# A change to a kernel

A Trainium2 kernel in Tile for eight cores. Each change is traced through the code before it is run; then its result is given, and at the end why.

## The inputs

From the reference program:

~~~python
kernel_name = 'mk_flamingo_gated_d1_seqx_r4_cf25af'
~~~

The reference program's inputs, by name, type and shape, before any split over the cores:

~~~text
x: bfloat16 [16, 512, 256]
ctx_512: bfloat16 [16, 1601, 128]
g_xattn: bfloat16 [1]
g_ffn: bfloat16 [1]
L0_xattn_Wk: bfloat16 [256, 256]
L0_xattn_bk: bfloat16 [256]
L0_xattn_Wq: bfloat16 [256, 256]
L0_xattn_bq: bfloat16 [256]
L0_xattn_Wv: bfloat16 [256, 256]
L0_xattn_bv: bfloat16 [256]
L0_xattn_Wck: bfloat16 [128, 256]
L0_xattn_bck: bfloat16 [256]
L0_xattn_Wcq: bfloat16 [256, 256]
L0_xattn_bcq: bfloat16 [256]
L0_xattn_Wcv: bfloat16 [128, 256]
L0_xattn_bcv: bfloat16 [256]
L0_xattn_Wp: bfloat16 [256, 256]
L0_xattn_bp: bfloat16 [256]
L0_ffn_Wg: bfloat16 [256, 32]
L0_ffn_W1: bfloat16 [32, 256, 128]
L0_ffn_W2: bfloat16 [32, 128, 256]
L0_ffn_W3: bfloat16 [32, 256, 128]
L0_ffn_Ws1: bfloat16 [256, 256]
L0_ffn_Ws2: bfloat16 [256, 256]
L0_ffn_Ws3: bfloat16 [256, 256]
~~~

## The kernel

This version passes the check below.

~~~python
import concourse.bass as bass
import concourse.tile as tile
from concourse import mybir
from concourse.masks import make_identity
from concourse.kernels.custom_comms.mesh import tile_mesh_alltoall_device
F32 = mybir.dt.float32
BF = mybir.dt.bfloat16
I32 = mybir.dt.int32
AF = mybir.ActivationFunctionType
OP = mybir.AluOpType
AX = mybir.AxisListType
PSUM = bass.MemoryType.PSUM
DRAM = bass.MemoryType.DRAM
T, D, NKC, CC, H, E, HID = 512, 256, 1601, 128, 16, 32, 128
NKT = 13
REM = NKC - 12 * 128
BLOCKS = [(0, 0, 256), (0, 256, 256), (1, 0, 256), (1, 256, 128), (1, 384, 128)]
GROUPS = [list(range(8))]
def input_shard_spec():
    return {}
def kernel(tc, ins, outs):
    nc = tc.nc
    V, S, G, PE = nc.vector, nc.scalar, nc.gpsimd, nc.tensor
    out = outs[0]
    pid = nc.partition_id()
    with (
        tc.tile_pool(name="const", bufs=1) as cp,
        tc.tile_pool(name="work", bufs=2) as wk,
        tc.tile_pool(name="probs", bufs=6) as pp,
        tc.tile_pool(name="dram", bufs=2, space=DRAM) as dp,
        tc.tile_pool(name="psS", bufs=2, space=PSUM) as psS,
        tc.tile_pool(name="psA", bufs=1, space=PSUM) as psA,
        tc.tile_pool(name="psY", bufs=1, space=PSUM) as psY,
        tc.tile_pool(name="psM", bufs=2, space=PSUM) as psM,
    ):
        def misc(dt=F32):
            return psM.tile([128, 512] if dt == F32 else [128, 1024], dt, name="m", tag="m")
        xt, cx = [], []
        for b in range(2):
            t = cp.tile([128, 4, D], BF, name=f"x{b}")
            xt.append(t)
            c = cp.tile([128, NKT, CC], BF, name=f"ctx{b}")
            V.memset(c[:, 12, :], 0.0)
            cx.append(c)
        def load_batch(b):
            src = ins["x"][bass.ds(pid * 2 + b, 1)].rearrange("o (t p) d -> p (o t) d", p=128)
            nc.sync.dma_start(out=xt[b][:], in_=src)
            cs = ins["ctx_512"][bass.ds(pid * 2 + b, 1)]
            nc.sync.dma_start(out=cx[b][:, 0:12, :], in_=cs[:, 0:1536, :].rearrange("o (t p) d -> p (o t) d", p=128))
            nc.sync.dma_start(out=cx[b][0:REM, 12, :], in_=cs[:, 1536:NKC, :].rearrange("o p d -> p (o d)"))
        wraw = {}
        def load_w(nm, q):
            w = ins["L0_xattn_" + nm]
            t = cp.tile([128, w.shape[0] // 128, D], BF, name=nm + "r")
            q.dma_start(out=t[:], in_=w.rearrange("(p c) f -> p c f", p=128))
            wraw[nm] = t
        for nm in ("Wq", "Wk", "Wv"):
            load_w(nm, S)
        load_batch(0)
        for nm in ("Wcq", "Wck", "Wcv"):
            load_w(nm, S)
        brow = cp.tile([6, D], BF, name="brow")
        for i, nm in enumerate(("bq", "bk", "bcq", "bck", "bv", "bcv")):
            S.dma_start(out=brow[i : i + 1, :], in_=ins["L0_xattn_" + nm].rearrange("(o f) -> o f", o=1))
        wp = cp.tile([128, 4, D], BF, name="wp")
        V.memset(wp[:], 0.0)
        for j in range(4):
            for s_ in range(2):
                nc.sync.dma_start(
                    out=wp[32 * j : 32 * j + 16, s_::2, :],
                    in_=ins["L0_xattn_Wp"].rearrange("(g j s d) f -> j s d g f", g=2, j=4, s=2, d=16)[j, s_],
                )
        bph = cp.tile([1, D], BF, name="bph")
        nc.sync.dma_start(out=bph[:], in_=ins["L0_xattn_bp"].rearrange("(o f) -> o f", o=1))
        V.tensor_scalar(bph[:], bph[:], 0.5, None, op0=OP.mult)
        nc.sync.dma_start(out=wp[16:17, 0, :], in_=bph[:])
        gx = cp.tile([128, 2], BF, name="gx")
        nc.sync.dma_start(out=gx[:, 0:1], in_=ins["g_xattn"].rearrange("(o f) -> o f", o=1).broadcast_to([128, 1]))
        nc.sync.dma_start(out=gx[:, 1:2], in_=ins["g_ffn"].rearrange("(o f) -> o f", o=1).broadcast_to([128, 1]))
        wg = cp.tile([128, 2, E], BF, name="wg")
        nc.sync.dma_start(out=wg[:], in_=ins["L0_ffn_Wg"].rearrange("(p c) e -> p c e", p=128))
        load_batch(1)
        w1 = cp.tile([128, E + 2, 2, HID], BF, name="w1")
        w3 = cp.tile([128, E + 2, 2, HID], BF, name="w3")
        w2 = cp.tile([128, E + 2, D], BF, name="w2")
        for s in range(2):
            nc.sync.dma_start(out=w1[:, E + s], in_=ins["L0_ffn_Ws1"][:, s * 128 : s * 128 + 128].rearrange("(p c) h -> p c h", p=128))
            nc.sync.dma_start(out=w3[:, E + s], in_=ins["L0_ffn_Ws3"][:, s * 128 : s * 128 + 128].rearrange("(p c) h -> p c h", p=128))
            nc.sync.dma_start(out=w2[:, E + s], in_=ins["L0_ffn_Ws2"][s * 128 : s * 128 + 128, :])
        for e0 in range(0, E, 8):
            nc.sync.dma_start(out=w1[:, e0 : e0 + 8].rearrange("p e c h -> p e (c h)"), in_=ins["L0_ffn_W1"][e0 : e0 + 8].rearrange("e (p c) h -> p e (c h)", p=128))
            nc.sync.dma_start(out=w3[:, e0 : e0 + 8].rearrange("p e c h -> p e (c h)"), in_=ins["L0_ffn_W3"][e0 : e0 + 8].rearrange("e (p c) h -> p e (c h)", p=128))
            nc.sync.dma_start(out=w2[:, e0 : e0 + 8], in_=ins["L0_ffn_W2"][e0 : e0 + 8].rearrange("e h d -> h e d"))
        ident = cp.tile([128, 128], BF, name="ident")
        make_identity(nc, ident[:])
        tri = cp.tile([128, 2, 128], BF, name="tri")
        G.memset(tri[:], 1.0)
        G.affine_select(out=tri[:], in_=tri[:], pattern=[[0, 2], [1, 128]], compare_op=OP.is_ge, fill=0.0, base=0, channel_multiplier=-1)
        tg = cp.tile([128, 2], F32, name="tg")
        S.activation(tg[:], gx[:], AF.Tanh)
        dsum = cp.tile([128, 64], F32, name="dsum")
        G.memset(dsum[:], 0.0)
        bias = cp.tile([128, 2, 4], F32, name="bias")
        for g in range(2):
            mt = misc(BF)
            PE.transpose(mt[:, 0:6], brow[:, g * 128 : (g + 1) * 128], ident[0:6, 0:6])
            V.tensor_copy(bias[:, g, :], mt[:, 0:4])
        brp = cp.tile([6, 4, 4, 32], BF, name="brp")
        G.memset(brp[:], 0.0)
        for g in range(2):
            for s_ in range(2):
                V.tensor_copy(brp[:, 2 * g + s_, :, 0:16], brow[:].rearrange("p (g j s d) -> p g s j d", g=2, j=4, s=2)[:, g, s_])
        bvs = cp.tile([128, 4], F32, name="bvs")
        for g in range(4):
            mt = misc(BF)
            PE.transpose(mt[:, 0:6], brp[:, g].rearrange("p j d -> p (j d)"), ident[0:6, 0:6])
            tb = wk.tile([128, 2], F32, name="tb")
            V.tensor_copy(tb[:], mt[:, 4:6])
            V.tensor_add(bvs[:, g : g + 1], tb[:, 0:1], tb[:, 1:2])
        half = cp.tile([128, 2], F32, name="half")
        hr = cp.tile([128, 4, 2, 16], BF, name="hr")
        G.memset(hr[:], 0.0)
        G.memset(hr[:, :, 0, :], 1.0)
        mt = misc(BF)
        PE.transpose(mt[:, 0:128], hr[:].rearrange("p j s d -> p (j s d)"), ident[:])
        V.tensor_copy(half[:, 0:1], mt[:, 0:1])
        V.tensor_scalar(half[:, 1:2], half[:, 0:1], -1.0, 1.0, op0=OP.mult, op1=OP.add)
        def rsqrt(var, n, nm):
            v = wk.tile([128, n], F32, name="rsv" + nm)
            V.tensor_scalar(v[:], var, 1e-5, None, op0=OP.add)
            ti = wk.tile([128, n], I32, name="rsi" + nm)
            V.tensor_scalar(ti[:], v[:].bitcast(I32), 1, None, op0=OP.logical_shift_right)
            y = wk.tile([128, n], F32, name="rsy" + nm)
            V.tensor_scalar(y[:].bitcast(I32), ti[:], -1.0, float(0x5F3759DF), op0=OP.mult, op1=OP.add)
            a = wk.tile([128, n], F32, name="rsa" + nm)
            for _ in range(4):
                V.tensor_tensor(a[:], y[:], y[:], op=OP.mult)
                V.tensor_tensor(a[:], a[:], v[:], op=OP.mult)
                V.tensor_scalar(a[:], a[:], -0.5, 1.5, op0=OP.mult, op1=OP.add)
                V.tensor_tensor(y[:], y[:], a[:], op=OP.mult)
            return y
        def layernorm(src, n, nm):
            mv = wk.tile([128, n, 2], F32, name="mv" + nm)
            for t in range(n):
                st = wk.tile([128, 6], F32, name="st" + nm)
                V.bn_stats(st[:], src(t))
                V.bn_aggr(mv[:, t, :], st[:])
            r = rsqrt(mv[:, :, 1], n, nm)
            xn = wk.tile([128, n, D], BF, name="xn" + nm, bufs=1)
            for t in range(n):
                V.tensor_scalar(xn[:, t, :], src(t), mv[:, t, 0:1], r[:, t : t + 1], op0=OP.subtract, op1=OP.mult)
            return xn
        kT, kcT, vS, vC, qT, qcT = {}, {}, {}, {}, {}, {}
        va_ready = {}
        def project(b):
            xn = layernorm(lambda t: xt[b][:, t, :], 4, "a")
            xT = wk.tile([128, 2, T], BF, name="xT", bufs=1)
            mt = misc(BF)
            mv_ = mt[:].rearrange("p (c t) -> p c t", c=2)
            for t in range(4):
                for c in range(2):
                    PE.transpose(mv_[:, c, t * 128 : (t + 1) * 128], xn[:, t, :].rearrange("p (d c) -> p c d", c=2)[:, c, :], ident[:])
            V.tensor_copy(xT[:], mv_)
            kT[b] = cp.tile([128, 2, T], BF, name=f"kT{b}")
            qT[b] = cp.tile([128, 4, T], BF, name=f"qT{b}")
            qcT[b] = cp.tile([128, 4, T], BF, name=f"qcT{b}")
            kcT[b] = cp.tile([128, 2, NKT * 128], BF, name=f"kcT{b}")
            vS[b] = cp.tile([128, 4 * H * 17 + 16], BF, name=f"vS{b}")
            vC[b] = cp.tile([128, NKT * H * 17 + 16], BF, name=f"vC{b}")
            vs_ = vS[b][:, 0 : 4 * H * 17].rearrange("p (t h d) -> p t h d", t=4, h=H)
            vc_ = vC[b][:, 0 : NKT * H * 17].rearrange("p (t h d) -> p t h d", t=NKT, h=H)
            G.memset(vS[b][:, 4 * H * 17 :], 0.0)
            G.memset(vC[b][:, NKT * H * 17 :], 0.0)
            G.memset(vs_[:, :, :, 16:17], 1.0)
            G.memset(vc_[:, 0:12, :, 16:17], 1.0)
            G.memset(vc_[:, 12, :, 16:17], 0.0)
            G.memset(vc_[0:REM, 12, :, 16:17], 1.0)
            def proj(nm, g):
                mt = misc()
                for c in range(2):
                    PE.matmul(mt[:], wraw[nm][:, c, g * 128 : (g + 1) * 128], xT[:, c, :], start=(c == 0), stop=(c == 1))
                return mt
            def qp(dst, nm, bi, g):
                mt = proj(nm, g)
                for s_ in range(2):
                    V.tensor_scalar(dst[:, 2 * g + s_, :], mt[:], bias[:, g, bi : bi + 1], half[:, s_ : s_ + 1], op0=OP.add, op1=OP.mult)
            def kp(g):
                mt = proj("Wk", g)
                V.tensor_scalar(kT[b][:, g, :], mt[:], bias[:, g, 1:2], None, op0=OP.add)
            def vproj():
                for t2 in range(2):
                    mt = misc()
                    for t in range(2):
                        for c in range(2):
                            PE.matmul(mt[:, t * 256 : t * 256 + 256], xT[:, c, (t2 * 2 + t) * 128 : (t2 * 2 + t + 1) * 128], wraw["Wv"][:, c, :], start=(c == 0), stop=(c == 1))
                    V.tensor_copy(vs_[:, t2 * 2 : t2 * 2 + 2, :, 0:16].rearrange("p t h d -> p (t h) d"), mt[:].rearrange("p (th d) -> p th d", d=16))
            qp(qT[b], "Wq", 0, 0)
            kp(0)
            vproj()
            ctxT = wk.tile([128, NKT * 128], BF, name="ctxT", bufs=1)
            for k0 in range(0, NKT, 8):
                n = min(8, NKT - k0)
                mt = misc(BF)
                for k in range(n):
                    PE.transpose(mt[:, k * 128 : (k + 1) * 128], cx[b][:, k0 + k, :], ident[:])
                V.tensor_copy(ctxT[:, k0 * 128 : (k0 + n) * 128], mt[:, 0 : n * 128])
            def kc(g):
                for k0 in range(0, NKT * 128, 512):
                    n = min(512, NKT * 128 - k0)
                    mt = misc()
                    PE.matmul(mt[:, 0:n], wraw["Wck"][:, 0, g * 128 : (g + 1) * 128], ctxT[:, k0 : k0 + n], start=True, stop=True)
                    V.tensor_scalar(kcT[b][:, g, k0 : k0 + n], mt[:, 0:n], bias[:, g, 3:4], None, op0=OP.add)
            qp(qcT[b], "Wcq", 2, 0)
            kc(0)
            for k0 in range(0, NKT, 2):
                n = min(2, NKT - k0)
                mt = misc()
                for k in range(n):
                    PE.matmul(mt[:, k * 256 : k * 256 + 256], ctxT[:, (k0 + k) * 128 : (k0 + k + 1) * 128], wraw["Wcv"][:, 0, :], start=True, stop=True)
                V.tensor_copy(vc_[:, k0 : k0 + n, :, 0:16].rearrange("p t h d -> p (t h) d"), mt[:, 0 : n * 256].rearrange("p (th d) -> p th d", d=16))
            qp(qT[b], "Wq", 0, 1)
            kp(1)
            qp(qcT[b], "Wcq", 2, 1)
            kc(1)
        dcol = [0]
        def attention(b, q0, Q):
            yT = wk.tile([128, 4, Q], BF, name=f"yT{Q}", bufs=1)
            for g in range(4):
                acc = psA.tile([128, 2, 256], F32, name="acc")
                for sc in range(2):
                    segs = []
                    if sc == 0:
                        for kt in range((q0 + Q) // 128):
                            lo = max(0, kt * 128 - q0)
                            segs.append((kt, lo, Q - lo, kt * 128 >= q0))
                    else:
                        segs = [(kt, 0, Q, False) for kt in range(NKT)]
                    steps, cur, w = [], [], 0
                    for s in segs:
                        if w + s[2] > 512:
                            steps.append(cur)
                            cur, w = [], 0
                        cur.append((s, w))
                        w += s[2]
                    steps.append(cur)
                    kk, qq, vv = (kT, qT, vS) if sc == 0 else (kcT, qcT, vC)
                    for st in steps:
                        W = st[-1][1] + st[-1][0][2]
                        for hp in range(2):
                            s_ps = psS.tile([128, 2, 512], F32, name="S")
                            for (kt, lo, wd, dg), off in st:
                                for jj in range(2):
                                    r = 32 * (hp * 2 + jj)
                                    PE.matmul(s_ps[:, jj, off : off + wd], kk[b][r : r + 32, g // 2, kt * 128 : (kt + 1) * 128], qq[b][r : r + 32, g, q0 + lo : q0 + lo + wd], start=True, stop=True)
                            P = pp.tile([128, 2, 512], BF, name="P")
                            S.activation(P[:, :, 0:W], s_ps[:, :, 0:W], AF.Exp, scale=0.25)
                            for (kt, lo, wd, dg), off in st:
                                if dg:
                                    G.tensor_tensor(P[:, :, off : off + 128], P[:, :, off : off + 128], tri[:], op=OP.mult)
                            for (kt, lo, wd, dg), off in st:
                                for jj in range(2):
                                    j = hp * 2 + jj
                                    vo = (kt * H + 8 * (g // 2) + 2 * j + g % 2) * 17
                                    PE.matmul(acc[32 * j : 32 * j + 32, sc, lo : lo + wd], vv[b][:, vo : vo + 32], P[:, jj, off : off + wd], start=(kt == segs[0][0]), stop=(kt == segs[-1][0]))
                sh = wk.tile([128, 2, 256], F32, name="sh", bufs=1)
                V.stream_shuffle(sh[:, :, 0:Q], acc[:, :, 0:Q], [16] * 32)
                rc = wk.tile([128, 2, 256], F32, name="rc", bufs=1)
                V.reciprocal(rc[:, :, 0:Q], sh[:, :, 0:Q])
                ty = wk.tile([128, 2, 256], F32, name="ty", bufs=1)
                V.tensor_tensor(ty[:, :, 0:Q], acc[:, :, 0:Q], rc[:, :, 0:Q], op=OP.mult)
                V.scalar_tensor_tensor(yT[:, g, :], ty[:, 0, 0:Q], bvs[:, g : g + 1], ty[:, 1, 0:Q], op0=OP.add, op1=OP.add)
                V.tensor_reduce(dsum[:, dcol[0] : dcol[0] + 1], sh[:, :, 0:Q], axis=AX.XY, op=OP.add)
                V.tensor_reduce(dsum[:, dcol[0] + 1 : dcol[0] + 2], rc[:, :, 0:Q], axis=AX.XY, op=OP.add)
                dcol[0] += 2
            return yT
        sndt = cp.tile([128, 8 * 512], BF, name="snd")
        G.memset(sndt[:], 0.0)
        macc = cp.tile([128, E], F32, name="macc")
        G.memset(macc[:], 0.0)
        def post(b, q0, Q, yT):
            n = Q // 128
            x2 = wk.tile([128, n, D], F32, name=f"x2_{n}")
            for t in range(n):
                mt = misc()
                for g in range(4):
                    PE.matmul(mt[:, 0:D], yT[:, g, t * 128 : (t + 1) * 128], wp[:, g, :], start=(g == 0), stop=(g == 3))
                V.scalar_tensor_tensor(x2[:, t, :], mt[:, 0:D], tg[:, 0:1], xt[b][:, q0 // 128 + t, :], op0=OP.mult, op1=OP.add)
            xn = layernorm(lambda t: x2[:, t, :], n, f"f{n}")
            xT2 = wk.tile([128, 2, Q], BF, name=f"xT2_{n}")
            mt = misc(BF)
            for t in range(n):
                for c in range(2):
                    PE.transpose(mt[:, c * Q + t * 128 : c * Q + (t + 1) * 128], xn[:, t, :].rearrange("p (d c) -> p c d", c=2)[:, c, :], ident[:])
            V.tensor_copy(xT2[:], mt[:, 0 : 2 * Q].rearrange("p (c q) -> p c q", c=2))
            mt = misc()
            for t in range(n):
                for c in range(2):
                    PE.matmul(mt[:, t * E : (t + 1) * E], xT2[:, c, t * 128 : (t + 1) * 128], wg[:, c, :], start=(c == 0), stop=(c == 1))
            lg = wk.tile([128, n, E], F32, name=f"lg{n}")
            V.tensor_copy(lg[:], mt[:, 0 : n * E].rearrange("p (t e) -> p t e", e=E))
            wT = wk.tile([E, Q], BF, name=f"wT{n}")
            mw = misc(BF)
            for t in range(n):
                mx = wk.tile([128, 8], F32, name="mx")
                V.max(mx[:], lg[:, t, :])
                ng = wk.tile([128, 1], F32, name="ng")
                V.tensor_scalar(ng[:], mx[:, 0:1], -1.0, None, op0=OP.mult)
                ex = wk.tile([128, E], F32, name="ex")
                sm = wk.tile([128, 1], F32, name="sm")
                S.activation(ex[:], lg[:, t, :], AF.Exp, bias=ng[:], accum_out=sm[:])
                V.tensor_copy(mx[:, 4:8], mx[:, 0:1].broadcast_to([128, 4]))
                rp = wk.tile([128, E], F32, name="rp")
                V.match_replace(rp[:], mx[:], lg[:, t, :], 3.0e38)
                mk = wk.tile([128, E], F32, name="mk")
                V.tensor_tensor(mk[:], rp[:], lg[:, t, :], op=OP.not_equal)
                G.tensor_tensor(macc[:], macc[:], mk[:], op=OP.add)
                rs = wk.tile([128, 1], F32, name="rs")
                V.reciprocal(rs[:], sm[:])
                wv = wk.tile([128, E], BF, name="wv")
                V.scalar_tensor_tensor(wv[:], ex[:], rs[:], mk[:], op0=OP.mult, op1=OP.mult)
                PE.transpose(mw[0:E, t * 128 : (t + 1) * 128], wv[:], ident[:])
            V.tensor_copy(wT[:], mw[0:E, 0:Q])
            wd = dp.tile([E, Q], BF, name=f"wd{n}")
            nc.sync.dma_start(out=wd[:], in_=wT[:])
            wbt = wk.tile([128, E * 256], BF, name="wb", bufs=1)
            wb = wbt[:, 0 : E * Q].rearrange("p (e q) -> p e q", e=E)
            nc.sync.dma_start(out=wbt[:, 0 : E * Q], in_=wd[:].rearrange("(o e) q -> o (e q)", o=1).broadcast_to([128, E * Q]))
            return x2, xT2, wb
        def ffn(b, q0, Q, x2, xT2, wb):
            n = Q // 128
            y = psY.tile([128, 2, D], F32, name="y")
            order = [E, E + 1] + list(range(E))
            for i, e in enumerate(order):
                h = misc()
                for k, w in enumerate((w1, w3)):
                    for c in range(2):
                        PE.matmul(h[:, k * 256 : k * 256 + Q], w[:, e, c, :], xT2[:, c, :], start=(c == 0), stop=(c == 1))
                th = wk.tile([128, Q], BF, name=f"th{n}", bufs=3)
                S.activation(th[:], h[:, 0:Q], AF.Tanh, scale=0.5)
                u = wk.tile([128, Q], BF, name=f"u{n}", bufs=3)
                V.scalar_tensor_tensor(u[:], th[:], 1.0, h[:, 0:Q], op0=OP.add, op1=OP.mult)
                v = wk.tile([128, Q], BF, name=f"v{n}", bufs=3)
                V.scalar_tensor_tensor(v[:], u[:], 0.5, h[:, 256 : 256 + Q], op0=OP.mult, op1=OP.mult)
                if e < E:
                    gm = wk.tile([128, Q], BF, name=f"g{n}", bufs=3)
                    G.tensor_tensor(gm[:], v[:], wb[:, e, :], op=OP.mult)
                else:
                    gm = v
                for t in range(n):
                    PE.matmul(y[:, t, :], gm[:, t * 128 : (t + 1) * 128], w2[:, e, :], start=(i == 0 and t == 0), stop=(i == E + 1), skip_group_check=True)
            snd = sndt[:, 0 : 8 * n * D].rearrange("p (r f) -> p r f", r=8)
            rcvt = wk.tile([128, 8 * 512], BF, name="rcv", bufs=1)
            rcv = rcvt[:, 0 : 8 * n * D].rearrange("p (r f) -> p r f", r=8)
            V.scalar_tensor_tensor(snd[:, 0, :].rearrange("p (t d) -> p t d", d=D), y[:, 0:n, :], tg[:, 1:2], x2[:], op0=OP.mult, op1=OP.add)
            tile_mesh_alltoall_device(tc, rcv, snd, replica_groups=GROUPS)
            for t in range(n):
                nc.sync.dma_start(
                    out=out.rearrange("(r b) q d -> b q r d", b=2)[b, q0 + t * 128 : q0 + (t + 1) * 128],
                    in_=rcv.rearrange("p r (t d) -> p t r d", d=D)[:, t],
                )
        project(0)
        prev = None
        done_proj1 = False
        for i, blk in enumerate(BLOCKS):
            yT = attention(*blk)
            cur = (blk, post(*blk, yT))
            if i == 0:
                project(1)
            if prev is not None:
                pass
            ffn(*cur[0], *cur[1])
~~~

## The check

Each version is built for the chip and then run in the instruction-level simulator with its race detector on. The run must end, and the outputs must be finite and agree with the reference within bounds. A version can fail by a data race, a semaphore race, a deadlock, NaN or inf, wrong values, a read of memory that it has not written, or a refusal by the build. The simulator fills memory that was never written with NaN and refuses most reads of bytes that still belong to an earlier tile. Tile gives a tile its slot at its first write; tiles of one tag take their slots in the order in which the code first writes them, while other ready work may be reordered; a deadlock over slots is found when the kernel is built.

## Change 1, to the kernel above

~~~diff
--- before.py
+++ after.py
@@ -11,13 +11,26 @@
 AX = mybir.AxisListType
 PSUM = bass.MemoryType.PSUM
 DRAM = bass.MemoryType.DRAM
+ET = mybir.EngineType
 T, D, NKC, CC, H, E, HID = 512, 256, 1601, 128, 16, 32, 128
 NKT = 13
 REM = NKC - 12 * 128
+TINY = 2.0**-43
 BLOCKS = [(0, 0, 256), (0, 256, 256), (1, 0, 256), (1, 256, 128), (1, 384, 128)]
 GROUPS = [list(range(8))]
 def input_shard_spec():
     return {}
+class Unit:
+    def __init__(self, gen, now):
+        self.gen, self.done = gen, False
+        self.now = now
+        self.step(now)
+    def step(self, now):
+        try:
+            self.cost, d = next(self.gen)
+            self.ready = now + d
+        except StopIteration:
+            self.done = True
 def kernel(tc, ins, outs):
     nc = tc.nc
     V, S, G, PE = nc.vector, nc.scalar, nc.gpsimd, nc.tensor
@@ -27,14 +40,20 @@
         tc.tile_pool(name="const", bufs=1) as cp,
         tc.tile_pool(name="work", bufs=2) as wk,
         tc.tile_pool(name="probs", bufs=6) as pp,
-        tc.tile_pool(name="dram", bufs=2, space=DRAM) as dp,
-        tc.tile_pool(name="psS", bufs=2, space=PSUM) as psS,
+        tc.tile_pool(name="dram", bufs=5, space=DRAM) as dp,
+        tc.tile_pool(name="psS", bufs=3, space=PSUM) as psS,
         tc.tile_pool(name="psA", bufs=1, space=PSUM) as psA,
-        tc.tile_pool(name="psY", bufs=1, space=PSUM) as psY,
-        tc.tile_pool(name="psM", bufs=2, space=PSUM) as psM,
+        tc.tile_pool(name="psM", bufs=1, space=PSUM) as psM,
+        tc.manual_schedule(engines={ET.PE, ET.Activation}),
     ):
+        wide = [True, 0]
         def misc(dt=F32):
-            return psM.tile([128, 512] if dt == F32 else [128, 1024], dt, name="m", tag="m")
+            if wide[0]:
+                wide[1] += 1
+                if wide[1] % 4:
+                    t = psS.tile([128, 1024] if dt == F32 else [128, 2048], dt, name="S", tag="S")
+                    return t[:, 0 : 512 if dt == F32 else 1024]
+            return psM.tile([128, 512] if dt == F32 else [128, 1024], dt, name="m", tag="m")[:]
         xt, cx = [], []
         for b in range(2):
             t = cp.tile([128, 4, D], BF, name=f"x{b}")
@@ -62,18 +81,11 @@
         brow = cp.tile([6, D], BF, name="brow")
         for i, nm in enumerate(("bq", "bk", "bcq", "bck", "bv", "bcv")):
             S.dma_start(out=brow[i : i + 1, :], in_=ins["L0_xattn_" + nm].rearrange("(o f) -> o f", o=1))
-        wp = cp.tile([128, 4, D], BF, name="wp")
-        V.memset(wp[:], 0.0)
-        for j in range(4):
-            for s_ in range(2):
-                nc.sync.dma_start(
-                    out=wp[32 * j : 32 * j + 16, s_::2, :],
-                    in_=ins["L0_xattn_Wp"].rearrange("(g j s d) f -> j s d g f", g=2, j=4, s=2, d=16)[j, s_],
-                )
-        bph = cp.tile([1, D], BF, name="bph")
-        nc.sync.dma_start(out=bph[:], in_=ins["L0_xattn_bp"].rearrange("(o f) -> o f", o=1))
-        V.tensor_scalar(bph[:], bph[:], 0.5, None, op0=OP.mult)
-        nc.sync.dma_start(out=wp[16:17, 0, :], in_=bph[:])
+        wp = cp.tile([128, 2, D], BF, name="wp")
+        nc.sync.dma_start(out=wp[:], in_=ins["L0_xattn_Wp"].rearrange("(c p) f -> p c f", p=128))
+        V.tensor_scalar(wp[:], wp[:], TINY, None, op0=OP.mult)
+        bpb = cp.tile([128, D], BF, name="bpb")
+        nc.sync.dma_start(out=bpb[:], in_=ins["L0_xattn_bp"].rearrange("(o f) -> o f", o=1).broadcast_to([128, D]))
         gx = cp.tile([128, 2], BF, name="gx")
         nc.sync.dma_start(out=gx[:, 0:1], in_=ins["g_xattn"].rearrange("(o f) -> o f", o=1).broadcast_to([128, 1]))
         nc.sync.dma_start(out=gx[:, 1:2], in_=ins["g_ffn"].rearrange("(o f) -> o f", o=1).broadcast_to([128, 1]))
@@ -98,25 +110,16 @@
         G.affine_select(out=tri[:], in_=tri[:], pattern=[[0, 2], [1, 128]], compare_op=OP.is_ge, fill=0.0, base=0, channel_multiplier=-1)
         tg = cp.tile([128, 2], F32, name="tg")
         S.activation(tg[:], gx[:], AF.Tanh)
-        dsum = cp.tile([128, 64], F32, name="dsum")
-        G.memset(dsum[:], 0.0)
-        bias = cp.tile([128, 2, 4], F32, name="bias")
+        bpg = cp.tile([128, D], F32, name="bpg")
+        G.tensor_scalar(bpg[:], bpb[:], tg[:, 0:1], None, op0=OP.mult)
+        bias = cp.tile([128, 2, 6], F32, name="bias")
         for g in range(2):
             mt = misc(BF)
             PE.transpose(mt[:, 0:6], brow[:, g * 128 : (g + 1) * 128], ident[0:6, 0:6])
-            V.tensor_copy(bias[:, g, :], mt[:, 0:4])
-        brp = cp.tile([6, 4, 4, 32], BF, name="brp")
-        G.memset(brp[:], 0.0)
-        for g in range(2):
-            for s_ in range(2):
-                V.tensor_copy(brp[:, 2 * g + s_, :, 0:16], brow[:].rearrange("p (g j s d) -> p g s j d", g=2, j=4, s=2)[:, g, s_])
-        bvs = cp.tile([128, 4], F32, name="bvs")
-        for g in range(4):
-            mt = misc(BF)
-            PE.transpose(mt[:, 0:6], brp[:, g].rearrange("p j d -> p (j d)"), ident[0:6, 0:6])
-            tb = wk.tile([128, 2], F32, name="tb")
-            V.tensor_copy(tb[:], mt[:, 4:6])
-            V.tensor_add(bvs[:, g : g + 1], tb[:, 0:1], tb[:, 1:2])
+            V.tensor_copy(bias[:, g, :], mt[:, 0:6])
+        bvs = cp.tile([128, 2], F32, name="bvs")
+        V.tensor_tensor(bvs[:], bias[:, :, 4], bias[:, :, 5], op=OP.add)
+        V.tensor_scalar(bvs[:], bvs[:], 1.0 / TINY, None, op0=OP.mult)
         half = cp.tile([128, 2], F32, name="half")
         hr = cp.tile([128, 4, 2, 16], BF, name="hr")
         G.memset(hr[:], 0.0)
@@ -151,184 +154,275 @@
                 V.tensor_scalar(xn[:, t, :], src(t), mv[:, t, 0:1], r[:, t : t + 1], op0=OP.subtract, op1=OP.mult)
             return xn
         kT, kcT, vS, vC, qT, qcT = {}, {}, {}, {}, {}, {}
-        va_ready = {}
+        done = set()
         def project(b):
             xn = layernorm(lambda t: xt[b][:, t, :], 4, "a")
             xT = wk.tile([128, 2, T], BF, name="xT", bufs=1)
-            mt = misc(BF)
-            mv_ = mt[:].rearrange("p (c t) -> p c t", c=2)
-            for t in range(4):
-                for c in range(2):
-                    PE.transpose(mv_[:, c, t * 128 : (t + 1) * 128], xn[:, t, :].rearrange("p (d c) -> p c d", c=2)[:, c, :], ident[:])
-            V.tensor_copy(xT[:], mv_)
             kT[b] = cp.tile([128, 2, T], BF, name=f"kT{b}")
             qT[b] = cp.tile([128, 4, T], BF, name=f"qT{b}")
             qcT[b] = cp.tile([128, 4, T], BF, name=f"qcT{b}")
             kcT[b] = cp.tile([128, 2, NKT * 128], BF, name=f"kcT{b}")
-            vS[b] = cp.tile([128, 4 * H * 17 + 16], BF, name=f"vS{b}")
-            vC[b] = cp.tile([128, NKT * H * 17 + 16], BF, name=f"vC{b}")
-            vs_ = vS[b][:, 0 : 4 * H * 17].rearrange("p (t h d) -> p t h d", t=4, h=H)
-            vc_ = vC[b][:, 0 : NKT * H * 17].rearrange("p (t h d) -> p t h d", t=NKT, h=H)
-            G.memset(vS[b][:, 4 * H * 17 :], 0.0)
-            G.memset(vC[b][:, NKT * H * 17 :], 0.0)
-            G.memset(vs_[:, :, :, 16:17], 1.0)
-            G.memset(vc_[:, 0:12, :, 16:17], 1.0)
-            G.memset(vc_[:, 12, :, 16:17], 0.0)
-            G.memset(vc_[0:REM, 12, :, 16:17], 1.0)
+            vS[b] = cp.tile([128, 4, H, 17], BF, name=f"vS{b}")
+            vC[b] = cp.tile([128, NKT, H, 17], BF, name=f"vC{b}")
+            G.memset(vS[b][:, :, :, 16:17], TINY)
+            G.memset(vC[b][:, 0:12, :, 16:17], TINY)
+            G.memset(vC[b][:, 12, :, 16:17], 0.0)
+            G.memset(vC[b][0:REM, 12, :, 16:17], TINY)
+            yield 560, 6000
+            mt = misc(BF)
+            mv_ = mt.rearrange("p (c t) -> p c t", c=2)
+            for t in range(4):
+                for c in range(2):
+                    PE.transpose(mv_[:, c, t * 128 : (t + 1) * 128], xn[:, t, :].rearrange("p (d c) -> p c d", c=2)[:, c, :], ident[:])
+            V.tensor_copy(xT[:], mv_)
+            yield 540, 1200
             def proj(nm, g):
                 mt = misc()
                 for c in range(2):
-                    PE.matmul(mt[:], wraw[nm][:, c, g * 128 : (g + 1) * 128], xT[:, c, :], start=(c == 0), stop=(c == 1))
+                    PE.matmul(mt, wraw[nm][:, c, g * 128 : (g + 1) * 128], xT[:, c, :], start=(c == 0), stop=(c == 1))
                 return mt
             def qp(dst, nm, bi, g):
                 mt = proj(nm, g)
                 for s_ in range(2):
-                    V.tensor_scalar(dst[:, 2 * g + s_, :], mt[:], bias[:, g, bi : bi + 1], half[:, s_ : s_ + 1], op0=OP.add, op1=OP.mult)
+                    V.tensor_scalar(dst[:, 2 * g + s_, :], mt, bias[:, g, bi : bi + 1], half[:, s_ : s_ + 1], op0=OP.add, op1=OP.mult)
+                done.add((nm, b, g))
             def kp(g):
                 mt = proj("Wk", g)
-                V.tensor_scalar(kT[b][:, g, :], mt[:], bias[:, g, 1:2], None, op0=OP.add)
-            def vproj():
-                for t2 in range(2):
-                    mt = misc()
-                    for t in range(2):
-                        for c in range(2):
-                            PE.matmul(mt[:, t * 256 : t * 256 + 256], xT[:, c, (t2 * 2 + t) * 128 : (t2 * 2 + t + 1) * 128], wraw["Wv"][:, c, :], start=(c == 0), stop=(c == 1))
-                    V.tensor_copy(vs_[:, t2 * 2 : t2 * 2 + 2, :, 0:16].rearrange("p t h d -> p (t h) d"), mt[:].rearrange("p (th d) -> p th d", d=16))
-            qp(qT[b], "Wq", 0, 0)
-            kp(0)
-            vproj()
+                V.tensor_scalar(kT[b][:, g, :], mt, bias[:, g, 1:2], None, op0=OP.add)
+                done.add(("Wk", b, g))
             ctxT = wk.tile([128, NKT * 128], BF, name="ctxT", bufs=1)
-            for k0 in range(0, NKT, 8):
-                n = min(8, NKT - k0)
+            def cT(k0):
+                n = min(4, NKT - k0)
                 mt = misc(BF)
                 for k in range(n):
                     PE.transpose(mt[:, k * 128 : (k + 1) * 128], cx[b][:, k0 + k, :], ident[:])
                 V.tensor_copy(ctxT[:, k0 * 128 : (k0 + n) * 128], mt[:, 0 : n * 128])
-            def kc(g):
-                for k0 in range(0, NKT * 128, 512):
-                    n = min(512, NKT * 128 - k0)
-                    mt = misc()
-                    PE.matmul(mt[:, 0:n], wraw["Wck"][:, 0, g * 128 : (g + 1) * 128], ctxT[:, k0 : k0 + n], start=True, stop=True)
-                    V.tensor_scalar(kcT[b][:, g, k0 : k0 + n], mt[:, 0:n], bias[:, g, 3:4], None, op0=OP.add)
-            qp(qcT[b], "Wcq", 2, 0)
-            kc(0)
-            for k0 in range(0, NKT, 2):
+            def kc(g, k0):
+                n = min(4, NKT - k0)
+                mt = misc()
+                PE.matmul(mt[:, 0 : n * 128], wraw["Wck"][:, 0, g * 128 : (g + 1) * 128], ctxT[:, k0 * 128 : (k0 + n) * 128], start=True, stop=True)
+                V.tensor_scalar(kcT[b][:, g, k0 * 128 : (k0 + n) * 128], mt[:, 0 : n * 128], bias[:, g, 3:4], None, op0=OP.add)
+                for k in range(k0, k0 + n):
+                    done.add(("Wck", b, g, k))
+            def vc(k0):
                 n = min(2, NKT - k0)
                 mt = misc()
                 for k in range(n):
                     PE.matmul(mt[:, k * 256 : k * 256 + 256], ctxT[:, (k0 + k) * 128 : (k0 + k + 1) * 128], wraw["Wcv"][:, 0, :], start=True, stop=True)
-                V.tensor_copy(vc_[:, k0 : k0 + n, :, 0:16].rearrange("p t h d -> p (t h) d"), mt[:, 0 : n * 256].rearrange("p (th d) -> p th d", d=16))
+                V.tensor_copy(vC[b][:, k0 : k0 + n, :, 0:16].rearrange("p t h d -> p (t h) d"), mt[:, 0 : n * 256].rearrange("p (th d) -> p th d", d=16))
+                for k in range(k0, k0 + n):
+                    done.add(("Wcv", b, k))
+            qp(qT[b], "Wq", 0, 0)
+            yield 540, 1500
+            kp(0)
+            yield 280, 1000
+            cT(0)
+            yield 540, 800
+            qp(qcT[b], "Wcq", 2, 0)
+            yield 280, 1500
+            kc(0, 0)
+            for t2 in range(2):
+                yield 540, 1000
+                mt = misc()
+                for t in range(2):
+                    for c in range(2):
+                        PE.matmul(mt[:, t * 256 : t * 256 + 256], xT[:, c, (t2 * 2 + t) * 128 : (t2 * 2 + t + 1) * 128], wraw["Wv"][:, c, :], start=(c == 0), stop=(c == 1))
+                V.tensor_copy(vS[b][:, t2 * 2 : t2 * 2 + 2, :, 0:16].rearrange("p t h d -> p (t h) d"), mt.rearrange("p (th d) -> p th d", d=16))
+                done.add(("Wv", b, t2 * 2))
+                done.add(("Wv", b, t2 * 2 + 1))
+            for k0 in range(0, NKT, 4):
+                if k0:
+                    yield 280, 1000
+                    cT(k0)
+                    yield 280, 800
+                    kc(0, k0)
+                for k in range(k0, min(NKT, k0 + 4), 2):
+                    yield 280, 1000
+                    vc(k)
+            yield 540, 1000
             qp(qT[b], "Wq", 0, 1)
+            yield 540, 1500
             kp(1)
+            yield 540, 1000
             qp(qcT[b], "Wcq", 2, 1)
-            kc(1)
-        dcol = [0]
-        def attention(b, q0, Q):
-            yT = wk.tile([128, 4, Q], BF, name=f"yT{Q}", bufs=1)
+            for k0 in range(0, NKT, 4):
+                yield 280, 1000
+                kc(1, k0)
+        now = [0.0]
+        units = []
+        proj_units = {}
+        def add_unit(gen):
+            u = Unit(gen, now[0])
+            units.append(u)
+            return u
+        def run_units(budget, span):
+            end = now[0] + span
+            while True:
+                for u in units:
+                    if not u.done and u.ready <= now[0] and u.cost <= budget:
+                        budget -= u.cost
+                        u.step(now[0] + 600)
+                        break
+                else:
+                    break
+            now[0] = end
+            units[:] = [u for u in units if not u.done]
+        def need(key):
+            u = proj_units[key[1]]
+            while key not in done:
+                u.step(now[0])
+                now[0] += 600
+        steps, cur, w = [], [], 0
+        for bi, (b, q0, Q) in enumerate(BLOCKS):
             for g in range(4):
-                acc = psA.tile([128, 2, 256], F32, name="acc")
-                for sc in range(2):
-                    segs = []
-                    if sc == 0:
-                        for kt in range((q0 + Q) // 128):
-                            lo = max(0, kt * 128 - q0)
-                            segs.append((kt, lo, Q - lo, kt * 128 >= q0))
-                    else:
-                        segs = [(kt, 0, Q, False) for kt in range(NKT)]
-                    steps, cur, w = [], [], 0
-                    for s in segs:
-                        if w + s[2] > 512:
+                segs = [(0, kt, max(0, kt * 128 - q0)) for kt in range((q0 + Q) // 128)] + [(1, kt, 0) for kt in range(NKT)]
+                for si, (sc, kt, lo) in enumerate(segs):
+                    last = si == len(segs) - 1
+                    while lo < Q:
+                        n = min(Q - lo, 512 - w)
+                        dg = sc == 0 and q0 + lo == kt * 128
+                        cur.append((bi, g, sc, kt, lo, n, w, dg, last and lo + n == Q, si == 0 and lo == 0))
+                        w += n
+                        lo += n
+                        if w == 512:
                             steps.append(cur)
                             cur, w = [], 0
-                        cur.append((s, w))
-                        w += s[2]
-                    steps.append(cur)
-                    kk, qq, vv = (kT, qT, vS) if sc == 0 else (kcT, qcT, vC)
-                    for st in steps:
-                        W = st[-1][1] + st[-1][0][2]
-                        for hp in range(2):
-                            s_ps = psS.tile([128, 2, 512], F32, name="S")
-                            for (kt, lo, wd, dg), off in st:
-                                for jj in range(2):
-                                    r = 32 * (hp * 2 + jj)
-                                    PE.matmul(s_ps[:, jj, off : off + wd], kk[b][r : r + 32, g // 2, kt * 128 : (kt + 1) * 128], qq[b][r : r + 32, g, q0 + lo : q0 + lo + wd], start=True, stop=True)
-                            P = pp.tile([128, 2, 512], BF, name="P")
-                            S.activation(P[:, :, 0:W], s_ps[:, :, 0:W], AF.Exp, scale=0.25)
-                            for (kt, lo, wd, dg), off in st:
-                                if dg:
-                                    G.tensor_tensor(P[:, :, off : off + 128], P[:, :, off : off + 128], tri[:], op=OP.mult)
-                            for (kt, lo, wd, dg), off in st:
-                                for jj in range(2):
-                                    j = hp * 2 + jj
-                                    vo = (kt * H + 8 * (g // 2) + 2 * j + g % 2) * 17
-                                    PE.matmul(acc[32 * j : 32 * j + 32, sc, lo : lo + wd], vv[b][:, vo : vo + 32], P[:, jj, off : off + wd], start=(kt == segs[0][0]), stop=(kt == segs[-1][0]))
-                sh = wk.tile([128, 2, 256], F32, name="sh", bufs=1)
-                V.stream_shuffle(sh[:, :, 0:Q], acc[:, :, 0:Q], [16] * 32)
-                rc = wk.tile([128, 2, 256], F32, name="rc", bufs=1)
-                V.reciprocal(rc[:, :, 0:Q], sh[:, :, 0:Q])
-                ty = wk.tile([128, 2, 256], F32, name="ty", bufs=1)
-                V.tensor_tensor(ty[:, :, 0:Q], acc[:, :, 0:Q], rc[:, :, 0:Q], op=OP.mult)
-                V.scalar_tensor_tensor(yT[:, g, :], ty[:, 0, 0:Q], bvs[:, g : g + 1], ty[:, 1, 0:Q], op0=OP.add, op1=OP.add)
-                V.tensor_reduce(dsum[:, dcol[0] : dcol[0] + 1], sh[:, :, 0:Q], axis=AX.XY, op=OP.add)
-                V.tensor_reduce(dsum[:, dcol[0] + 1 : dcol[0] + 2], rc[:, :, 0:Q], axis=AX.XY, op=OP.add)
-                dcol[0] += 2
-            return yT
-        sndt = cp.tile([128, 8 * 512], BF, name="snd")
-        G.memset(sndt[:], 0.0)
+        if cur:
+            steps.append(cur)
+        yqs = {}
+        x2s = {}
+        def normalise(bi, g, acc):
+            b, q0, Q = BLOCKS[bi]
+            n = Q // 128
+            if g == 0:
+                yqs[bi] = wk.tile([128, n, D], BF, name=f"yq{n}")
+            rc = wk.tile([128, 2, 2, 4], F32, name="rc")
+            V.reciprocal(rc[:, 0:n], acc[:, 0:n, :, :, 16])
+            ty = wk.tile([128, 2, 2, 4, 16], F32, name="ty")
+            V.tensor_tensor(ty[:, 0:n].rearrange("p a b c d -> p (a b c) d"), acc[:, 0:n, :, :, 0:16].rearrange("p a b c d -> p (a b c) d"), rc[:, 0:n].rearrange("p a b c -> p (a b c)").unsqueeze(2).broadcast_to([128, n * 8, 16]), op=OP.mult)
+            for t in range(n):
+                dst = yqs[bi][:, t, :].rearrange("p (g r s d) -> p g s r d", g=2, r=4, s=2)[:, g // 2, g % 2]
+                V.tensor_tensor(dst, ty[:, t, 0], ty[:, t, 1], op=OP.add)
+            if g == 3:
+                add_unit(post(bi))
+        def emit_S(st):
+            sp = [psS.tile([128, 1024], F32, name="S", tag="S")[:].rearrange("p (h q) -> p h q", h=2) for _ in range(2)]
+            for bi, g, sc, kt, lo, n, off, dg, last, first in st:
+                b, q0, Q = BLOCKS[bi]
+                need(("Wq" if sc == 0 else "Wcq", b, g // 2))
+                need(("Wk", b, g // 2) if sc == 0 else ("Wck", b, g // 2, kt))
+            for bi, g, sc, kt, lo, n, off, dg, last, first in st:
+                b, q0, Q = BLOCKS[bi]
+                kk, qq = (kT, qT) if sc == 0 else (kcT, qcT)
+                for j in range(4):
+                    r = 32 * j
+                    PE.matmul(sp[j // 2][:, j % 2, off : off + n], kk[b][r : r + 32, g // 2, kt * 128 : (kt + 1) * 128], qq[b][r : r + 32, g, q0 + lo : q0 + lo + n], start=True, stop=True)
+            return sp
+        def emit_exp(st, sp):
+            W = st[-1][6] + st[-1][5]
+            Ps = []
+            for hp in range(2):
+                P = pp.tile([128, 2, 512], BF, name="P")
+                Ps.append(P)
+                S.activation(P[:, :, 0:W], sp[hp][:, :, 0:W], AF.Exp, scale=0.25)
+            for s in st:
+                if s[7]:
+                    for P in Ps:
+                        G.tensor_tensor(P[:, :, s[6] : s[6] + 128], P[:, :, s[6] : s[6] + 128], tri[:], op=OP.mult)
+            return Ps
+        avq = []
+        accs = {}
+        def emit_AV():
+            while avq:
+                (bi, g, sc, kt, lo, n, off, dg, last, first), Ps = avq.pop(0)
+                b, q0, Q = BLOCKS[bi]
+                need(("Wv" if sc == 0 else "Wcv", b, kt))
+                if first:
+                    accs[0] = psA.tile([128, 2, 2, 4, 17], F32, name="acc")
+                vv = vS if sc == 0 else vC
+                for i in range(n // 128):
+                    for j in range(4):
+                        PE.matmul(accs[0][:, lo // 128 + i, sc, j, :], Ps[j // 2][:, j % 2, off + i * 128 : off + (i + 1) * 128], vv[b][:, kt, 8 * (g // 2) + 2 * j + g % 2, :], start=(first and i == 0 and j == 0), stop=(last and i == n // 128 - 1), skip_group_check=True)
+                if last:
+                    normalise(bi, g, accs[0])
+                    return
         macc = cp.tile([128, E], F32, name="macc")
         G.memset(macc[:], 0.0)
-        def post(b, q0, Q, yT):
+        def post(bi):
+            b, q0, Q = BLOCKS[bi]
             n = Q // 128
-            x2 = wk.tile([128, n, D], F32, name=f"x2_{n}")
-            for t in range(n):
-                mt = misc()
-                for g in range(4):
-                    PE.matmul(mt[:, 0:D], yT[:, g, t * 128 : (t + 1) * 128], wp[:, g, :], start=(g == 0), stop=(g == 3))
-                V.scalar_tensor_tensor(x2[:, t, :], mt[:, 0:D], tg[:, 0:1], xt[b][:, q0 // 128 + t, :], op0=OP.mult, op1=OP.add)
+            yq = yqs[bi]
+            xb = wk.tile([128, n, D], F32, name=f"xb{n}")
+            for t in range(n):
+                G.tensor_tensor(xb[:, t, :], xt[b][:, q0 // 128 + t, :], bpg[:], op=OP.add)
+            yield 80 * 2 * n, 1200
+            yT = wk.tile([128, 2, Q], BF, name=f"yT{n}")
+            mt = misc(BF)
+            for t in range(n):
+                for c in range(2):
+                    PE.transpose(mt[:, c * Q + t * 128 : c * Q + (t + 1) * 128], yq[:, t, c * 128 : (c + 1) * 128], ident[:])
+            for c in range(2):
+                V.tensor_scalar(yT[:, c, :], mt[:, c * Q : (c + 1) * Q], bvs[:, c : c + 1], None, op0=OP.add)
+            yield 280 * n, 1000
+            x2 = cp.tile([128, n, D], F32, name=f"x2_{bi}")
+            mt = misc()
+            for t in range(n):
+                for c in range(2):
+                    PE.matmul(mt[:, t * D : (t + 1) * D], yT[:, c, t * 128 : (t + 1) * 128], wp[:, c, :], start=(c == 0), stop=(c == 1))
+            V.scalar_tensor_tensor(x2[:], mt[:, 0 : n * D].rearrange("p (t d) -> p t d", d=D), tg[:, 0:1], xb[:], op0=OP.mult, op1=OP.add)
             xn = layernorm(lambda t: x2[:, t, :], n, f"f{n}")
-            xT2 = wk.tile([128, 2, Q], BF, name=f"xT2_{n}")
+            yield 80 * 2 * n, 5500
+            xT2 = cp.tile([128, 2, Q], BF, name=f"xT2_{bi}")
             mt = misc(BF)
             for t in range(n):
                 for c in range(2):
                     PE.transpose(mt[:, c * Q + t * 128 : c * Q + (t + 1) * 128], xn[:, t, :].rearrange("p (d c) -> p c d", c=2)[:, c, :], ident[:])
             V.tensor_copy(xT2[:], mt[:, 0 : 2 * Q].rearrange("p (c q) -> p c q", c=2))
+            yield 60 * n, 900
             mt = misc()
             for t in range(n):
                 for c in range(2):
                     PE.matmul(mt[:, t * E : (t + 1) * E], xT2[:, c, t * 128 : (t + 1) * 128], wg[:, c, :], start=(c == 0), stop=(c == 1))
             lg = wk.tile([128, n, E], F32, name=f"lg{n}")
             V.tensor_copy(lg[:], mt[:, 0 : n * E].rearrange("p (t e) -> p t e", e=E))
-            wT = wk.tile([E, Q], BF, name=f"wT{n}")
-            mw = misc(BF)
-            for t in range(n):
-                mx = wk.tile([128, 8], F32, name="mx")
-                V.max(mx[:], lg[:, t, :])
-                ng = wk.tile([128, 1], F32, name="ng")
-                V.tensor_scalar(ng[:], mx[:, 0:1], -1.0, None, op0=OP.mult)
-                ex = wk.tile([128, E], F32, name="ex")
-                sm = wk.tile([128, 1], F32, name="sm")
-                S.activation(ex[:], lg[:, t, :], AF.Exp, bias=ng[:], accum_out=sm[:])
-                V.tensor_copy(mx[:, 4:8], mx[:, 0:1].broadcast_to([128, 4]))
+            mx = wk.tile([128, n, 8], F32, name=f"mx{n}")
+            ng = wk.tile([128, n], F32, name=f"ng{n}")
+            for t in range(n):
+                V.max(mx[:, t, :], lg[:, t, :])
+            V.tensor_scalar(ng[:], mx[:, :, 0], -1.0, None, op0=OP.mult)
+            yield 0, 1500
+            ex = wk.tile([128, n, E], F32, name=f"ex{n}")
+            sm = wk.tile([128, n], F32, name=f"sm{n}")
+            for t in range(n):
+                S.activation(ex[:, t, :], lg[:, t, :], AF.Exp, bias=ng[:, t : t + 1], accum_out=sm[:, t : t + 1])
+            wv = wk.tile([128, n, E], BF, name=f"wv{n}")
+            rs = wk.tile([128, n], F32, name=f"rs{n}")
+            V.reciprocal(rs[:], sm[:])
+            for t in range(n):
+                V.tensor_copy(mx[:, t, 4:8], mx[:, t, 0:1].broadcast_to([128, 4]))
                 rp = wk.tile([128, E], F32, name="rp")
-                V.match_replace(rp[:], mx[:], lg[:, t, :], 3.0e38)
+                V.match_replace(rp[:], mx[:, t, :], lg[:, t, :], 3.0e38)
                 mk = wk.tile([128, E], F32, name="mk")
                 V.tensor_tensor(mk[:], rp[:], lg[:, t, :], op=OP.not_equal)
                 G.tensor_tensor(macc[:], macc[:], mk[:], op=OP.add)
-                rs = wk.tile([128, 1], F32, name="rs")
-                V.reciprocal(rs[:], sm[:])
-                wv = wk.tile([128, E], BF, name="wv")
-                V.scalar_tensor_tensor(wv[:], ex[:], rs[:], mk[:], op0=OP.mult, op1=OP.mult)
-                PE.transpose(mw[0:E, t * 128 : (t + 1) * 128], wv[:], ident[:])
+                V.scalar_tensor_tensor(wv[:, t, :], ex[:, t, :], rs[:, t : t + 1], mk[:], op0=OP.mult, op1=OP.mult)
+            yield 80 * n, 3000
+            wT = wk.tile([E, Q], BF, name=f"wT{n}")
+            mw = misc(BF)
+            for t in range(n):
+                PE.transpose(mw[0:E, t * 128 : (t + 1) * 128], wv[:, t, :], ident[:])
             V.tensor_copy(wT[:], mw[0:E, 0:Q])
-            wd = dp.tile([E, Q], BF, name=f"wd{n}")
+            wd = dp.tile([E, Q], BF, name=f"wd{bi}", bufs=1)
             nc.sync.dma_start(out=wd[:], in_=wT[:])
+            x2s[bi] = (x2, xT2, wd)
+        def ffn(bi):
+            b, q0, Q = BLOCKS[bi]
+            x2, xT2, wd = x2s[bi]
+            n = Q // 128
             wbt = wk.tile([128, E * 256], BF, name="wb", bufs=1)
             wb = wbt[:, 0 : E * Q].rearrange("p (e q) -> p e q", e=E)
             nc.sync.dma_start(out=wbt[:, 0 : E * Q], in_=wd[:].rearrange("(o e) q -> o (e q)", o=1).broadcast_to([128, E * Q]))
-            return x2, xT2, wb
-        def ffn(b, q0, Q, x2, xT2, wb):
-            n = Q // 128
-            y = psY.tile([128, 2, D], F32, name="y")
+            y = psA.tile([128, 2, D], F32, name="y", tag="acc")
             order = [E, E + 1] + list(range(E))
             for i, e in enumerate(order):
                 h = misc()
@@ -348,24 +442,47 @@
                     gm = v
                 for t in range(n):
                     PE.matmul(y[:, t, :], gm[:, t * 128 : (t + 1) * 128], w2[:, e, :], start=(i == 0 and t == 0), stop=(i == E + 1), skip_group_check=True)
-            snd = sndt[:, 0 : 8 * n * D].rearrange("p (r f) -> p r f", r=8)
-            rcvt = wk.tile([128, 8 * 512], BF, name="rcv", bufs=1)
-            rcv = rcvt[:, 0 : 8 * n * D].rearrange("p (r f) -> p r f", r=8)
-            V.scalar_tensor_tensor(snd[:, 0, :].rearrange("p (t d) -> p t d", d=D), y[:, 0:n, :], tg[:, 1:2], x2[:], op0=OP.mult, op1=OP.add)
-            tile_mesh_alltoall_device(tc, rcv, snd, replica_groups=GROUPS)
-            for t in range(n):
-                nc.sync.dma_start(
-                    out=out.rearrange("(r b) q d -> b q r d", b=2)[b, q0 + t * 128 : q0 + (t + 1) * 128],
-                    in_=rcv.rearrange("p r (t d) -> p t r d", d=D)[:, t],
-                )
-        project(0)
-        prev = None
-        done_proj1 = False
-        for i, blk in enumerate(BLOCKS):
-            yT = attention(*blk)
-            cur = (blk, post(*blk, yT))
-            if i == 0:
-                project(1)
-            if prev is not None:
-                pass
-            ffn(*cur[0], *cur[1])
+            send(bi, y)
+        sndt = cp.tile([128, 8 * 256], BF, name="snd")
+        G.memset(sndt[:], 0.0)
+        def send(bi, y):
+            b, q0, Q = BLOCKS[bi]
+            x2 = x2s[bi][0]
+            n = Q // 128
+            snd = sndt[:].rearrange("p (r f) -> p r f", r=8)
+            for t in range(n):
+                rcvt = wk.tile([128, 8 * 256], BF, name="rcv", bufs=1)
+                rcv = rcvt[:].rearrange("p (r f) -> p r f", r=8)
+                V.scalar_tensor_tensor(snd[:, 0, :], y[:, t, :], tg[:, 1:2], x2[:, t, :], op0=OP.mult, op1=OP.add)
+                tile_mesh_alltoall_device(tc, rcv, snd, replica_groups=GROUPS)
+                nc.sync.dma_start(out=out.rearrange("(r b) q d -> b q r d", b=2)[b, q0 + t * 128 : q0 + (t + 1) * 128], in_=rcv)
+        proj_units[0] = Unit(project(0), 0.0)
+        sp = emit_S(steps[0])
+        Ps = emit_exp(steps[0], sp)
+        add_unit(proj_units[0].gen and iter(()))
+        units.append(proj_units[0])
+        wide[0] = False
+        for i in range(len(steps)):
+            prev = (steps[i], Ps)
+            if i + 1 < len(steps):
+                if any(BLOCKS[s[0]][0] == 1 for s in steps[i + 1]) and 1 not in proj_units:
+                    proj_units[1] = add_unit(project(1))
+                sp = emit_S(steps[i + 1])
+            emit_AV()
+            avq += [(s, Ps) for s in steps[i]]
+            if proj_units[0].done and 1 not in proj_units:
+                proj_units[1] = add_unit(project(1))
+            run_units(800, 1808)
+            if i + 1 < len(steps):
+                Ps = emit_exp(steps[i + 1], sp)
+        while avq:
+            emit_AV()
+        wide[0] = True
+        while units:
+            u = units[0]
+            if u.done:
+                units.pop(0)
+            else:
+                u.step(now[0])
+        for bi in range(len(BLOCKS)):
+            ffn(bi)
~~~

### Trace

1. Hunks in order.
 - `Unit` wraps a generator with cost and ready time. `TINY = 2.0**-43`.
 - Pools: `psS` 3 bufs, `psM` 1, `psY` removed, and `tc.manual_schedule` fixes PE and Activation order.
 - `misc` takes tag "S" three times in four while `wide[0]` is True, and now returns an AP.
 - `wp` is [128,2,D] scaled by TINY. `bpb`/`bpg` replace the bias row in `wp`. `bias` widens to 6 columns and `bvs` is [128,2].
 - `project` becomes a generator with `done` keys. vS/vC are 4-D, with TINY in column 16.
 - Attention becomes 512-column `steps`, `emit_S`, `emit_exp`, `emit_AV` and `normalise`, with acc [128,2,2,4,17].
 - `post` is a generator. `x2` and `xT2` move to `cp`, one tag per block.
 - `ffn` runs last, with y in tag "acc". `send` exchanges 256 columns per tile, through snd/rcv of half size.

2. PSUM. An S tile of 1024 fp32 is 4096 B, two banks; three make six. acc is 272*4 = 1088 B and y is 2048 B under the same tag: one bank. psM takes one. The total is eight of eight.

3. SBUF, bytes per partition.
 - `cp`: x 4096, ctx 6656, raw weights 4608, w1/w2/w3 52224, kT 4096, qT 8192, qcT 8192, kcT 13312, vS 4352, vC 14144, x2 8192, xT2 4096, snd 4096, wp 1024, bpg 1024. The rest (brow, bpb, ident, tri, hr, macc, wg and 32 to 64 B tiles) is 2496. Sum 140800.
 - `wk`: layernorm tags 4736, xT 2048, ctxT 3328, yq 3072, rc and ty 2176, xb 6144, yT 3072, lg 768, router tiles 2240, wT 1536, wb 16384, th/u/v/g 9216, rcv 4096. Sum 58816.
 - probs 12288. Total 211904, against about 208 KiB.
 - The old text by the same count is about 212160: smaller x2/xT2 in total, but larger snd, rcv, sh and rc. The new one is slightly smaller, so space holds.

4. Step list. Block 0, each g: self 256+128, cross 13*256, so 3712 columns; four groups give 14848 = 29 steps. Block 1: 4224*4 = 33 steps. Block 2: 29. Block 3: 2048*4 = 16. Block 4: 2176*4 = 17. All are whole, so W is always 512 and `emit_exp` reads only written columns. Step 0 is self kt0 (256), kt1 (128), cross kt0 (128 of 256); the rest of kt0 opens step 1 with lo=128. `dg` holds only where q0+lo equals kt*128, and pieces are multiples of 128, so the `tri` product covers exactly the diagonal square.

5. Could `need` loop for ever or find a missing name? The keys ("Wq",b,g), ("Wcq",...), ("Wk",...), ("Wck",b,g,k), ("Wv",b,t) and ("Wcv",b,k) are all added by `qp`, `kp`, `kc`, the Wv loop and `vc`. The final `kc(1, 12)` runs before StopIteration, so its key lands. proj_units[1] exists before any b=1 step: the `any(BLOCKS[s[0]][0] == 1 ...)` line creates it before `emit_S`. The odd `iter(())` unit is done at once and `run_units` tests `not u.done` before reading `ready`.

6. S slots. `emit_S` names two tiles and then `need` may run `misc` with wide True. Those misc tiles are written first, so they take slots first, and each is drained by V inside the same generator step. Later, `wide[0] = False`. S(i+1) needs two of three slots; exp(i) stands earlier in the ACT order and needs only S(i). No cycle.

7. P slots. `emit_AV` returns after a `last`, leaving a remainder of step i-1. At exp(i+1) the live tiles are from i-1, i and i+1, six in all. Can the remainder of i-2 still be queued? A group spans at least four steps, so a step has at most one `last`; the next call finishes i-2 before returning. Six buffers suffice.

8. acc bits. In one bank, only the matmul with `first and i == 0 and j == 0` has start. The Trainium skill's PSUM page says `first_mm` clears the bank's bits and that later groups on disjoint columns then overwrite first and add afterwards. The 16 slices of 17 columns are disjoint and all span 128 partitions; for Q=256 the i=1 slices also begin on clear bits. The accumulation is right.

9. Row tiles. K=32 at r=0,32,64,96 writes sp[j//2][:, j%2]: one bank per row tile, so different row tiles do not share a bank within a step. Slot reuse waits for the exp.

10. Could the two-slot `yq2` jam, with block 2 waiting for post(0) transposes placed later on PE? post(0) begins near step 29 and shares the 800 budget with project(1), about 29 stages. Its 560 stage runs in trips where project is not ready (1500+600 exceeds 1808, or the 6000 delay) and freely after about step 56. `normalise(2,0)` comes near step 69, after it. yq1 serves blocks 3 and 4 with two slots. No jam is found.

11. Algebra. Column 16 gives TINY*sum, so `ty` is y*2^43, near 1e13: finite in fp32 and bf16. `bvs` carries 1/TINY and `wp` TINY, powers of two that cancel. Head 8*(g//2)+2*j+g%2 goes to dst (g r s d) with r=j, s=g%2, matching `wp` "(c p)" and bvs column c. Padded keys get value 0, since `cx` row 12 was cleared, and column 16 is 0 there by `G.memset(vC[b][:, 12, :, 16:17], 0.0)`, with TINY written only to rows 0:REM. `x2` = tg*mt + (x + tg*bp) equals the old form.

12. Operands. `normalise` takes one PSUM input per V instruction; the (a b c) merge has strides 136, 68, 17, which fold. `xb` and `bpg` on GpSimd read SBUF only. `mx[:, t, 4:8]` is rewritten after `ng` reads column 0.

13. Tail. `wd{bi}` is written in `post`, and all units drain before `ffn`. h: start on the second half clears bits only after the first pair finished. The two sends per block reuse snd and rcv: the snd overwrite follows the previous exchange's read, and rcv's single slot is freed by the out DMA. The body of `tile_mesh_alltoall_device` is not printed; repeated reuse of one snd and one rcv slot was already its usage, now eight calls instead of five. Shapes [128,8,256] agree on both sides.

14. Forecast: no step ends in a fault. The riskiest new access is the shared acc bank, closed by `start=(first and i == 0 and j == 0)`; the next is the back-to-back exchange, whose handshake is unseen. A pass is expected.

Verdict before the run: it passes the check (chance of passing: 77 in 100).

### Result

The version passed the check.

## Why change 1 passed

A near version deadlocked:

~~~text
concourse.bass_interp.DeadlockException: Deadlock detected!
Tile xb2_3872 (needed by I-3873, InstTensorTensor from kernel.py::357) is waiting for a slot of tag 'xb2' (without tag= or offset=, a tile's tag is its name) of pool 'work' (bufs=2); all of that tag's slots are held by xb2_1520, xb2_2789.
Tile xT_565 (needed by I-734, InstTensorCopy from kernel.py::177) is waiting for a slot of tag 'xT' (without tag= or offset=, a tile's tag is its name) of pool 'work' (bufs=1); all of that tag's slots are held by xT_260.
[cut]
~~~

From that version to this one:

~~~diff
--- before.py
+++ after.py
@@ -471,5 +471,5 @@
             emit_AV()
             avq += [(s, Ps) for s in steps[i]]
-            if i == 4:
+            if proj_units[0].done and 1 not in proj_units:
                 proj_units[1] = add_unit(project(1))
             run_units(800, 1808)
~~~

The easiest break is a slot cycle in one of the one-buffer tags that `project` writes, such as `xT = wk.tile([128, 2, T], BF, name="xT", bufs=1)`, and likewise `ctxT`. `xT` has `bufs=1`, so `project(1)` may claim `xT` only after every reader in `project(0)` has been issued. `if proj_units[0].done and 1 not in proj_units` ensures that. The last generator step runs `kc(1, 12)` and ends, so `done` means that no reader of `xT` or `ctxT` is left to write. The other starting line, for b=1 steps, comes after block 0 has already required the g//2=1 keys.

The near version starts `project(1)` at `i == 4`, while `project(0)` still owes `qp(qT[b], "Wq", 0, 1)`, `kp(1)` and `qp(qcT[b], "Wcq", 2, 1)`, which read `xT`. Its message shows I-734, an InstTensorCopy (likely `V.tensor_copy(xT[:], mv_)`), waiting for `xT_565` while `xT_260` holds the only slot. Likely that copy also leaves the single `psM` buffer undrained, so later PE work, with the readers that would free `xT_260`, cannot pass. The `xb2_3872` wait is likely downstream. The slot rule comes from the message, the order from the code.

On a chip. No chip run of this version is shown, and a pass in the simulator leaves that open.

The trace in hindsight. The forecast was right, but the deciding place was missed. Step 5 examined only the `any(BLOCKS[s[0]][0] == 1 ...)` line, and no step asked when `project(1)` may claim `xT` or `ctxT`; steps 6, 7 and 10 covered other slots.

Step 3 is false: "raw weights 4608" should be 5120 (four of 1024, two of 512), so "Sum 140800" is 141312 and "Total 211904" is 212416, about 400 bytes under about 212,800. Its "about 212160" for the old text recounts to 212640; the new is still smaller. Step 10 rested on estimated step numbers, and its 560 stage is not the one that reads `yq`: the transposes run in the 320 stage. Step 13 rested on the unprinted exchange, and its "two sends per block" is false for blocks 3 and 4, where n is 1 and `send` makes one exchange; its count of eight calls is right. The pass settles the space and `yq2` doubts, and the exchange doubt in the simulator only.

To carry over. When a change interleaves two runs of a generator under a fixed PE order, list the tags with bufs=1 that both runs write, and check that the second run cannot start before the first has issued its last reader.
